# A change to a kernel

A Trainium2 kernel in raw Bass. Each change is traced through the code before it is run; then its result is given, and at the end why.

## The inputs

From the reference program:

~~~python
kernel_name = 'mk_conv_attn_hybrid_d2_conv_nchw512_r2_d289b2'
~~~

The reference program's inputs, by name, type and shape:

~~~text
x: float32 [8, 256, 32, 32]
L0_conv_norm_w: float32 [256]
L0_conv_norm_b: float32 [256]
L0_conv_qkv_w: float32 [768, 256]
L0_conv_qkv_b: float32 [768]
L0_conv_proj_w: float32 [256, 256]
L0_conv_proj_b: float32 [256]
L1_attn_W_K: float32 [256, 256]
L1_attn_b_K: float32 [256]
L1_attn_W_Q: float32 [256, 256]
L1_attn_b_Q: float32 [256]
L1_attn_W_V: float32 [256, 256]
L1_attn_b_V: float32 [256]
L1_attn_W_O: float32 [256, 256]
L1_attn_b_O: float32 [256]
L1_ffn_expert_sel: float32 [32, 256]
L1_ffn_keys: float32 [32, 256, 64]
L1_ffn_values: float32 [32, 64, 256]
~~~

## The kernel

This version passes the check below. Parts that the changes do not touch are left out, as marked.

~~~python
from contextlib import ExitStack
import numpy as np
import concourse.bass as bass
from concourse import mybir
ACT = mybir.ActivationFunctionType
ALU = mybir.AluOpType
AX_X = mybir.AxisListType.X
F32 = mybir.dt.float32
F32R = mybir.dt.float32r
BF16 = mybir.dt.bfloat16
P = 128
HALF = 512
HEADS_PER_GROUP = 4
MASKED = -1.0e30
def spread(main, side):
    out, done = [], 0
    for n, step in enumerate(main):
        out.append(step)
        upto = len(side) * (n + 1) // len(main)
        out += side[done:upto]
        done = upto
    return out
def rows_later(steps, by=2):
    out, held = [], []
    for s in steps:
        if s[0] == "row":
            held.append([s, by])
            continue
        out.append(s)
        for h in held:
            h[1] -= 1
        out += [h[0] for h in held if h[1] == 0]
        held = [h for h in held if h[1] > 0]
    return out + [h[0] for h in held]
class Steps:
    def __init__(self, tiles, halves, channel_tiles, expert_tiles):
        self.tiles, self.halves, self.groups, self.experts = tiles, halves, channel_tiles, expert_tiles
    def qk(self, st, g, halves=None):
        out = []
        for hf in range(self.halves) if halves is None else halves:
            out += [("qk", st, g, "q", hf), ("qk", st, g, "k", hf), ("stack", st, g, hf)]
        return out
    def v(self, st):
        return [("v", st, n) for n in range(self.tiles // 2)]
    def top(self, st, g, hf):
        per_half = self.tiles // self.halves
        key_halves = range(hf + 1) if st else range(self.halves)
        out = []
        for pr in range(HEADS_PER_GROUP // 2):
            for i in range(per_half * hf, per_half * (hf + 1)):
                out += [("top", st, g, pr, i, kh) for kh in key_halves]
            out += [("peak", st, g, pr, hf)] if len(key_halves) > 1 else []
            out += [("row", st, g, pr, hf)]
        return out
    def mix(self, st, g, hf, wide):
        last = self.tiles // self.halves * (hf + 1) if st else self.tiles
        return [("mix", st, g, hf, k, wide) for k in range(last)]
    def out(self, st, hf):
        return [("out", st, hf, ct) for ct in range(self.groups)]
    def first(self):
        return [("stats",), ("gn",), ("split", 0), ("split", 1)] + self.qk(0, 0) + self.v(0)[:2]
    def experts_of(self, tops):
        ups = [("up", hf, j) for hf in range(self.halves) for j in range(self.experts)]
        steps = spread(ups, tops) if tops else ups
        at = steps.index(("up", 0, self.experts - 1)) + 1
        behind = at + 2 if tops else at
        return steps[:at] + [("lower", 0)] + steps[at:behind] + [("down", 0)] + steps[behind:] + [("lower", 1)]
    def batch(self, experts):
        tops = rows_later(self.top(0, 0, 0) + self.top(0, 0, 1) + self.top(0, 1, 0) + self.top(0, 1, 1))
        if experts:
            steps = self.qk(0, 1, [0]) + [("logits",)] + self.v(0)[2:] + self.qk(0, 1, [1]) + [("inputs",)]
            steps += tops[:3] + [("turn",)] + tops[3:10] + self.experts_of(tops[10:])
        else:
            steps = self.v(0)[2:] + self.qk(0, 1) + tops
        a, b, c, d = (self.mix(0, g, hf, True) for hf in (0, 1) for g in (0, 1))
        steps += ([("down", 1)] if experts else []) + a + b[:1] + [("norm", 0, 0, 0), b[1], ("div", 0, 0, 0), b[2], ("fin", 0, 0, 0)] + b[3:]
        steps += c[:1] + [("norm", 0, 1, 0), c[1], ("div", 0, 1, 0), c[2], ("fin", 0, 1, 0), c[3]] + self.out(0, 0)
        steps += [c[4], ("lna", 0, 0), c[5], ("lnb", 0, 0), c[6], c[7], ("parts", 0)]
        steps += d[:1] + [("norm", 0, 0, 1), d[1]] + self.qk(1, 0, [0]) + [("div", 0, 0, 1), d[2], ("fin", 0, 0, 1)]
        t = rows_later(self.top(1, 0, 0))
        steps += d[3:5] + spread(d[5:8] + self.v(1)[:2], t)
        e, f, g, h = (self.mix(1, g, hf, hf == g) for hf in (0, 1) for g in (0, 1))
        t = rows_later(self.top(1, 1, 0))
        steps += e[:1] + [("norm", 0, 1, 1)] + self.qk(1, 1, [0]) + [("div", 0, 1, 1), e[1], e[2], ("fin", 0, 1, 1)]
        steps += [e[3]] + t[:3] + self.out(0, 1) + t[3:8] + [("lna", 0, 1)] + t[8:]
        steps += f[:1] + [("norm", 1, 0, 0), ("lnb", 0, 1), f[1], f[2], ("parts", 1), ("div", 1, 0, 0)]
        steps += self.qk(1, 0, [1]) + [("fin", 1, 0, 0)] + self.v(1)[2:]
        steps += spread([f[3]] + self.qk(1, 1, [1]), rows_later(self.top(1, 0, 1)))
        m = [g[1], ("div", 1, 1, 0), g[2], ("fin", 1, 1, 0)] + g[3:]
        t = rows_later(self.top(1, 1, 1))
        steps += g[:1] + [("norm", 1, 1, 0)] + spread(m[:-1], t[:-1]) + [m[-1], t[-1]]
        steps += h[:1] + [("norm", 1, 0, 1), h[1], ("div", 1, 0, 1), h[2], ("fin", 1, 0, 1), ("stats",), h[3]]
        steps += self.out(1, 0) + [("gn",), h[4], ("lna", 1, 0), h[5], ("split", 0), ("lnb", 1, 0), h[6], h[7]]
        steps += [("norm", 1, 1, 1), ("div", 1, 1, 1)] + self.qk(0, 0, [0]) + [("fin", 1, 1, 1)] + self.v(0)[:2]
        steps += self.out(1, 1)
        steps += [("split", 1), ("lna", 1, 1)] + self.qk(0, 0, [1]) + [("lnb", 1, 1)]
        return steps
    def last(self):
        return [("logits",), ("inputs",), ("turn",)] + self.experts_of([]) + [("down", 1)]
LINKS = {"stats": 3, "gn": 8, "div": 2, "lna": 1, "lnb": 5, "logits": 5}
N_CONSTS = 15
def added_up(s):
    return s[1] == 0 and s[4] < 7
def events(steps):
    kinds = {}
    def add(kind, key):
        kinds.setdefault(kind, {})[key] = len(kinds.get(kind, {})) + 1
    turn = {"one": 0, "two": 0}
    def use(bank, key):
        add(f"{bank}{turn[bank] % 2}", key)
        turn[bank] += 1
    for s in steps:
        kind = s[0]
        add(kind, s)
        if kind in ("gn", "qk", "v", "out", "lna", "lnb", "logits", "turn", "up"):
            use("one", s)
        if kind == "mix":
            for n in range(2 if s[5] else HEADS_PER_GROUP):
                use("two" if s[5] else "one", s + (n,))
        if kind in ("top", "row"):
            use("two", s)
        if kind in ("norm", "down"):
            add("acc", s)
        if kind == "mix" and added_up(s):
            add("add", s)
        if kind in ("split", "parts", "inputs"):
            add("acts", s)
        if kind == "stack":
            add(f"stacks{s[2]}{s[3]}", s[:3])
        for n in range(LINKS.get(kind, 0)):
            add("link", s + (n,))
    return kinds
def kernel_body(nc: bass.Bass, x, mats, vecs, norm_wb, sel_t, experts, out, w_dram):
    B, C, T = x.shape
    E = sel_t.shape[2]
    H = experts.shape[0] * P // E
    CT = C // P
    NH = T // HALF
    TT = T // P
    PH = HALF // P
    G = HEADS_PER_GROUP
    HD = P // G
    MID = 3 * HD
    ET = E * H // P
    EPT = P // H
    RING = 4
    SCALE = float(HD) ** -0.5
    NORM_GROUP = C // 32
    STACK = 16 * 3
    assert NH == 2 and ET * NH % RING == 0 and 4 * C == T
    plan = Steps(TT, NH, CT, ET)
    SECTIONS = {"first": plan.first(), "head": plan.batch(False), "body": plan.batch(True), "last": plan.last()}
    EVENTS = {name: events(steps) for name, steps in SECTIONS.items()}
    BEFORE = {"first": [], "head": ["first"], "body": ["first", "head"], "last": ["first", "head"]}
    class Section:
        def __init__(self, name, it=None):
            self.name, self.it = name, it
            self.steps, self.no = SECTIONS[name], EVENTS[name]
        def total(self, name, kind):
            return len(EVENTS[name].get(kind, {}))
        def value(self, kind, n, each=1):
            n += sum(self.total(b, kind) for b in BEFORE[self.name])
            if self.name == "body":
                return ((self.it - 1) * self.total("body", kind) + n) * each
            if self.name == "last":
                return ((B - 1) * self.total("body", kind) + n) * each
            return n * each
        def any(self, kind, n):
            value = n + sum(self.total(b, kind) for b in BEFORE[self.name])
            return value + ((B - 1) * self.total("body", kind) if self.name == "last" else 0) > 0
        def bank(self, u):
            return next((b, self.no[b][u]) for b in ("one0", "one1", "two0", "two1") if u in self.no.get(b, {}))
    def cols(st, i, kh):
        return min(HALF, P * (i + 1) - HALF * kh) if st else HALF
    def stacked_pairs(j):
        hi_hi, hi_lo, lo_hi = slice(0, 4, 2), slice(0, 4, 3), slice(1, 3, 1)
        return (hi_lo, hi_hi, lo_hi) if j % 2 else (hi_hi, hi_lo, lo_hi)
    def first(st, hf, k):
        return max(0, P * (k - PH * hf)) if st else 0
    def last_tile(st, hf):
        return (PH * (hf + 1) if st else TT) - 1
    def last_mix(sec, s):
        _, st, g, hf = s
        return next(m for m in sec.no["mix"] if m[1:5] == (st, g, hf, last_tile(st, hf)))
    def half(hf):
        return slice(HALF * hf, HALF * hf + HALF)
    with ExitStack() as ctx:
        def sb(name, shape, dt=F32):
            return ctx.enter_context(nc.sbuf_tensor(name, shape, dt))
        def sem(name):
            return ctx.enter_context(nc.semaphore(name))
# ... lines 192 to 214 left out
        probs = sb("probs", [P, 2, G, HALF])
# ... lines 216 to 238 left out
        ps_two = ctx.enter_context(nc.psum_tensor("ps_two", [P, 2, T], F32))
        ps_one = ctx.enter_context(nc.psum_tensor("ps_one", [P, 2, HALF], F32))
        ps_acc = ctx.enter_context(nc.psum_tensor("ps_acc", [P, 2, HALF], F32))
# ... lines 242 to 268 left out
        row_ready = sem("row_ready")
        mixed = sem("mixed")
        added = sem("added")
        acc_read = sem("acc_read")
        out_read = sem("out_read")
# ... lines 274 to 289 left out
        def f(ap):
            return ap.bitcast(F32)
        def run(eng, emit):
            emit(Section("first"), None)
            emit(Section("head"), 0)
            with eng.Fori(1, B) as it:
                emit(Section("body", it), it)
            emit(Section("last"), B)
        block = ctx.enter_context(nc.Block())
        @block.sync
        def _(sp):
# ... lines 301 to 306 left out
            def emit(sec, it):
                def hold(semaphore, kind, n, each=1):
                    sp.wait_ge(semaphore, sec.value(kind, n, each))
                    sp.sem_inc(passed, 1)
                def read(u):
                    b, n = sec.bank(u)
                    hold(bank_read[b], b, n)
                for s in sec.steps:
                    if s[0] == "stack":
# ... lines 316 to 318 left out
                        if st:
                            hold(acc_read, "acc", sec.no["acc"][("norm", 0, g, NH - 1)])
                        elif g == 0 and sec.name != "first":
                            hold(acc_read, "acc", sec.no["acc"][("norm", 1, g, NH - 1)])
                        elif sec.name == "body":
                            hold(acc_read, "acc", 0)
# ... lines 325 to 334 left out
                    if s[0] == "turn":
                        read(s)
                        for i in range(TT):
                            sp.dma_start(w_dram[:, P * i:P * i + P],
                                         w_turn[E * (i % PH):E * (i % PH) + E, i // PH, :]).then_inc(gates_out, 16)
                    if s[0] == "down":
                        hf = s[1]
                        hold(acc_read, "acc", sec.no["acc"][s])
                        where = out[B - 1:B] if sec.name == "last" else out[bass.ds(it - 1, 1)]
                        sp.dma_start(where.rearrange("a (k p) t -> p (a k) t", p=P)[:, :, half(hf)],
                                     x_res[:, :, half(hf)]).then_inc(stored[hf], 16)
            run(sp, emit)
            last = Section("last")
            sp.wait_ge(gates_out, last.value("turn", 1, 16 * TT))
            for hf in range(NH):
                sp.wait_ge(stored[hf], last.value("turn", 1, 16))
        @block.gpsimd
        def _(pool):
# ... lines 353 to 376 left out
            def emit(sec, it):
                def hold(semaphore, kind, n, each=1):
                    pool.wait_ge(semaphore, sec.value(kind, n, each))
                    pool.sem_inc(passed_too, 1)
                def load_expert(m):
                    pool.dma_start(expert_sb[:, m % RING, :], experts[m % ET]).then_inc(expert_in[m % RING], 16)
                def load_gates(m):
                    hf, j = divmod(m, ET)
                    row = w_dram[EPT * j:EPT * j + EPT, half(hf)]
                    pool.dma_start(gate_bc[:, m % RING, :],
                                   bass.AP(row.tensor, row.offset, [[T, EPT], [0, H], [1, HALF]])
                                   ).then_inc(gate_in[m % RING], 16)
                def lower(m, upper_parts, parts, c, lowered):
                    pool.wait_ge(upper_parts, sec.value("up", m + 1))
                    pool.tensor_tensor(parts[:, 2 + m % 2, :], expert_sb[:, m % RING, c:c + C],
                                       f(parts[:, m % 2, :]), ALU.subtract).then_inc(lowered, 1)
                for s in sec.steps:
# ... lines 394 to 407 left out
                    if s[0] == "up":
# ... lines 409 to 412 left out
                        if m + RING < NH * ET:
                            hold(vals_down, "up", m + 1)
                            load_expert(m + RING)
                        if 1 <= m and m - 1 + RING < NH * ET:
                            b, n = sec.bank(("up",) + divmod(m - 1, ET))
                            hold(bank_read[b], b, n)
# ... lines 419 to 421 left out
        def _(pe):
            def split(acc, lhs, rhs, start, stop):
                (lh, ll), (rh, rl) = lhs, rhs
                pe.matmul(acc, lh, rh, start=start, stop=False)
                pe.matmul(acc, lh, rl, start=False, stop=False)
                return pe.matmul(acc, ll, rh, start=False, stop=stop)
            def parts(m, k, lo, hi):
                return w_hi[:, m, k, lo:hi], w_lo[:, m, k, lo:hi]
            def expert(both, m, n):
                return both[:, m % 2, P * n:P * n + P], both[:, 2 + m % 2, P * n:P * n + P]
            def acts(k, lo, hi):
                return act_hi[:, k, lo:hi], act_lo[:, k, lo:hi]
            def emit(sec, it):
                def bank(u):
                    b, n = sec.bank(u)
                    if sec.any(b, n - 1):
                        pe.wait_ge(bank_read[b], sec.value(b, n - 1))
                    return (ps_one if b[:3] == "one" else ps_two)[:, int(b[3]), :]
                def filled(mm, u):
                    mm.then_inc(bank_full[sec.bank(u)[0]], 1)
                def read(u):
                    b, n = sec.bank(u)
                    pe.wait_ge(bank_read[b], sec.value(b, n))
                def times_values(s):
                    _, st, g, hf, k, wide = s
                    a = first(st, hf, k)
                    n = 2 if wide else G
                    read(s + (n - 2,))
                    read(s + (n - 1,))
                    if k == 0:
                        if g == 0:
                            pe.wait_ge(v_ready, sec.value("v", sec.no["v"][("v", st, (last_tile(st, hf) - 1) // 2)]))
                        if sec.any("acc", sec.no["acc"][("norm", st, g, hf)] - 1):
                            pe.wait_ge(acc_read, sec.value("acc", sec.no["acc"][("norm", st, g, hf)] - 1))
                        if sec.any("norm", sec.no["norm"][("norm", st, g, hf)] - 1):
                            pe.wait_ge(out_read, sec.value("norm", sec.no["norm"][("norm", st, g, hf)] - 1))
                    for j in range(G):
                        c = P * g + HD * j
                        mm = pe.matmul(ps_acc[HD * j:HD * j + HD, 0, a:HALF], v_sb[:, k, c:c + HD],
                                       probs[:, sec.no["mix"][s] % 2, j, a:HALF],
                                       start=(k == 0), stop=(k == last_tile(st, hf)))
                    if added_up(s):
                        mm.then_inc(mixed, 1)
                def sums(s):
                    _, st, g, hf, k, wide = s
                    a = first(st, hf, k)
                    last = k == last_tile(st, hf)
                    for j in range(G):
                        mm = pe.matmul(ps_acc[HD * j:HD * j + HD, 1, a:HALF], ones32[:],
                                       probs[:, sec.no["mix"][s] % 2, j, a:HALF],
                                       start=(k == 0 or st == 0), stop=last and st == 1)
                    if st == 0:
                        pe.wait_ge(added, sec.value("add", sec.no["add"][("mix", st, g, hf, k - 1, wide)]))
                        for j in range(G):
                            mm = pe.matmul(ps_acc[HD * j:HD * j + HD, 1, :], ones32[:], psums[:, j, :],
                                           start=False, stop=True)
                    mm.then_inc(mixed, 1)
                def times_down(hf, j):
                    m = hf * ET + j
                    pe.wait_ge(gated_down, sec.value("up", m + 1))
                    pe.wait_ge(vals_down, sec.value("up", m + 1))
                    if j == 0:
                        pe.wait_ge(acc_read, sec.value("acc", sec.no["acc"][("down", hf)] - 1))
                    for ct in range(CT):
                        mm = split(ps_acc[:, ct, :], expert(vals_parts, m, ct), (gated_hi[:, m % 2, :], gated_lo[:, m % 2, :]),
                                   j == 0, j == ET - 1)
                    mm.then_inc(downed, 1)
                for s in sec.steps:
                    kind = s[0]
                    if kind == "gn":
                        pe.wait_ge(gn_stats, sec.value("gn", sec.no["gn"][s]))
                        filled(pe.matmul(bank(s)[:, 0:2 * CT], block_w[:],
                                         small[:, 0, :, :].rearrange("p k s -> p (k s)"),
                                         start=True, stop=True), s)
                    elif kind == "qk":
                        _, st, g, w, hf = s
                        key = ("parts", hf) if st else ("split", hf)
                        if g == 0:
                            pe.wait_ge(acts_lo, sec.value("acts", sec.no["acts"][key]))
                        acc = bank(s)
                        m = 4 * st + "qk".index(w)
                        for k in range(CT):
                            mm = split(acc, parts(m, k, P * g, P * g + P),
                                       acts(k, HALF * hf, HALF * hf + HALF), k == 0, k == CT - 1)
                        filled(mm, s)
                    elif kind == "v":
# ... lines 508 to 515 left out
                    elif kind == "top":
                        _, st, g, pr, i, kh = s
                        heads = (2 * pr, 2 * pr + 1)
                        if i % PH == 0 and kh == 0:
                            for hf in [i // PH] if st else range(NH) if i == 0 else []:
                                n = sec.no[f"stacks{g}{hf}"][("stack", st, g)] if st or g else 0
                                for j in heads:
                                    pe.wait_ge(stacked[g][hf][j], sec.value(f"stacks{g}{hf}", n, STACK))
                        acc = bank(s)
                        n_keys = cols(st, i, kh)
                        diag = st == 1 and i // PH == kh
                        for e, j in enumerate(heads):
                            rows = slice(HD * e, HD * e + HD)
# ... lines 529 to 534 left out
                    elif kind == "row":
# ... lines 536 to 547 left out
                        filled(mm, s)
                    elif kind == "mix":
                        _, st, g, hf, k, wide = s
                        if k == 0:
                            pe.wait_ge(row_ready, sec.value("row", sec.no["row"][("row", st, g, G // 2 - 1, hf)]))
                        a = first(st, hf, k)
                        diag = st == 1 and k >= PH * hf
                        per = 2 if wide else 1
                        for n in range(G // per):
                            if n == 2 and k > 0:
                                times_values(("mix", st, g, hf, k - 1, wide))
                            u = s + (n,)
                            acc = bank(u)
# ... lines 561 to 568 left out
                        if k > 0:
                            if wide:
                                times_values(("mix", st, g, hf, k - 1, wide))
                            if not added_up(("mix", st, g, hf, k - 1, wide)):
                                sums(("mix", st, g, hf, k - 1, wide))
                    elif kind == "norm":
                        _, st, g, hf = s
                        times_values(last_mix(sec, s))
                        sums(last_mix(sec, s))
                    elif kind == "out":
                        _, st, hf, ct = s
                        pe.wait_ge(att_lo, sec.value("fin", sec.no["fin"][("fin", st, CT - 1, hf)]))
                        acc = bank(s)
                        for k in range(CT):
# ... lines 583 to 615 left out
                    elif kind == "up":
# ... lines 617 to 625 left out
                        if j > 1:
                            times_down(hf, j - 2)
                    elif kind == "down":
                        times_down(s[1], ET - 2)
                        times_down(s[1], ET - 1)
            pe.wait_ge(consts, N_CONSTS)
            pe.wait_ge(fills, 2)
            pe.wait_ge(weights_hi, 1)
            pe.wait_ge(weights_lo, 1)
            run(pe, emit)
        @block.scalar
        def _(act):
            act.preload_act_table_set("natural_log_exp_and_others")
            staged = probs[:, :, :, :].rearrange("p a g t -> p (a g t)")
            act.wait_ge(weights_in, 64)
            act.copy(w_hi[:, :, :, :].rearrange("p m k c -> p (m k c)"), staged).then_inc(weights_hi, 1)
            act.wait_ge(weights_lo, 1)
            def emit(sec, it):
                def full(u):
                    b, n = sec.bank(u)
                    act.wait_ge(bank_full[b], sec.value(b, n))
                    return (ps_one if b[:3] == "one" else ps_two)[:, int(b[3]), :]
                def read(u):
                    b, n = sec.bank(u)
                    act.wait_ge(bank_read[b], sec.value(b, n))
                def done(ins, u):
                    ins.then_inc(bank_read[sec.bank(u)[0]], 1)
                def logarithms():
                    return sec.value("gn", gn_seen) + sec.value("lnb", lnb_seen) + sec.value("div", div_seen)
                def inverse_root(out_, var, ready):
                    act.activation(out_, var, ACT.Ln).then_inc(logged, 1)
                    act.wait_ge(logged, logarithms())
                    act.activation(out_, out_, ACT.Exp, scale=-0.5).then_inc(ready, 1)
                def upper_keys(m):
                    r = m % RING
                    act.wait_ge(expert_in[r], (sec.value("turn", 0) * (NH * ET // RING) + m // RING + 1) * 16)
                    act.copy(keys_parts[:, m % 2, :], expert_sb[:, r, 0:C]).then_inc(keys_up, 1)
                gn_seen = lnb_seen = div_seen = 0
                adds_seen = []
                for s in sec.steps:
                    kind = s[0]
                    if kind == "gn":
                        gn_seen += 1
                        act.wait_ge(gn_var, sec.value("gn", gn_seen))
                        inverse_root(small[:, 5, :, 0], small[:, 4, :, 0], gn_root)
                    elif kind == "split":
                        hf = s[1]
                        act.wait_ge(xt_ready, sec.value("split", sec.no["split"][s]))
                        if sec.name != "first":
                            read(("out", 1, hf, CT - 1))
                        act.copy(act_hi[:, :, half(hf)], xt[:, :, :]).then_inc(acts_hi, 1)
                    elif kind == "qk":
                        _, st, g, w, hf = s
                        acc = full(s)
                        if w == "q":
                            other = 1 - g
                            n = {(0, 0): 2, (0, 1): 0, (1, 0): 1, (1, 1): 1}[(st, g)] if sec.name != "first" else 0
                            for j in range(G):
                                if sec.any(f"stacks{other}{hf}", n):
                                    act.wait_ge(stacked[other][hf][j], sec.value(f"stacks{other}{hf}", n, STACK))
                        m = 4 * st + "qk".index(w)
                        act.activation(nat[:, 2 * "qk".index(w), half(hf)], acc, ACT.Identity,
                                       bias=bias[:, m, g:g + 1]).then_inc(nat_hi_ready, 1)
                    elif kind == "v":
                        _, st, n = s
                        done(act.copy(v_sb[:, 2 * n:2 * n + 2, :].rearrange("p i c -> p (i c)"), full(s)), s)
                        b, number = sec.bank(s)
                        act.wait_ge(bank_read[b], sec.value(b, number))
                        act.sem_inc(v_ready, 1)
                    elif kind == "row":
                        _, st, g, pr, hf = s
                        b, n = sec.bank(s)
                        acc = full(s).rearrange("p (e t) -> p e t", e=2)
                        done(act.copy(q_st[MID:MID + 1, g, 2 * pr:2 * pr + 2, half(hf)], acc[MID:MID + 1, :, :]), s)
                        act.wait_ge(bank_read[b], sec.value(b, n))
                        act.sem_inc(row_ready, 1)
                    elif kind == "mix":
                        _, st, g, hf, k, wide = s
                        a = first(st, hf, k)
                        n = sec.no["mix"][s]
                        if sec.any("mix", n - 2):
                            act.wait_ge(mixed, sec.value("mix", n - 2))
                        if len(adds_seen) > 1 and sec.any("add", adds_seen[-2]):
                            act.wait_ge(added, sec.value("add", adds_seen[-2]))
                        adds_seen.append(sec.no["add"].get(s, adds_seen[-1] if adds_seen else 0))
                        if n <= 2 and sec.name == "body":
                            act.wait_ge(acc_read, sec.value("acc", sec.no["acc"][("down", NH - 1)]))
                        per = 2 if wide else 1
                        for i in range(G // per):
                            acc = full(s + (i,)).rearrange("p (g t) -> p g t", g=per)
                            done(act.activation(probs[:, n % 2, per * i:per * i + per, a:HALF], acc[:, :, a:HALF],
                                                ACT.Exp, scale=SCALE), s + (i,))
                    elif kind == "norm":
                        _, st, g, hf = s
                        act.wait_ge(mixed, sec.value("mix", sec.no["mix"][last_mix(sec, s)]))
                        if sec.any("norm", sec.no["norm"][s] - 1):
                            act.wait_ge(att_ready, sec.value("div", sec.no["norm"][s] - 1))
                        act.copy(o_sb[:], ps_acc[:, 0, :]).then_inc(out_read, 1)
                    elif kind == "div":
                        _, st, g, hf = s
                        if sec.any("lnb", lnb_seen):
                            act.wait_ge(xn_ready, sec.value("lnb", lnb_seen))
                        div_seen += 1
                        act.wait_ge(acc_read, sec.value("acc", sec.no["acc"][("norm",) + s[1:]]))
                        act.activation(rstd[:], rsum[:], ACT.Ln).then_inc(logged, 1)
                        act.wait_ge(logged, logarithms())
                        act.activation(rstd[:], rstd[:], ACT.Exp, scale=-1.0).then_inc(inverse, 1)
                    elif kind == "fin":
                        _, st, g, hf = s
                        act.wait_ge(att_ready, sec.value("div", sec.no["norm"][("norm",) + s[1:]]))
                        act.activation(act_hi[:, g, half(hf)], rsum[:], ACT.Identity,
                                       bias=bias[:, 4 * st + 2, g:g + 1]).then_inc(att_hi, 1)
                    elif kind == "lna":
                        _, ln, hf = s
                        read(s)
                        n = lnb_seen
                        if sec.any("lnb", n):
                            act.wait_ge(squared_read, sec.value("lnb", n))
                        act.activation(squares[:, :, :], xn[:, :, half(hf)], ACT.Square).then_inc(squared, 1)
                    elif kind == "lnb":
                        _, ln, hf = s
                        lnb_seen += 1
                        read(s)
                        if sec.any("lnb", lnb_seen - 1):
                            act.wait_ge(xn_ready, sec.value("lnb", lnb_seen - 1))
                        act.wait_ge(att_ready, sec.value("div", div_seen))
                        inverse_root(rstd[:], var_sb[:], ln_root)
                    elif kind == "parts":
# ... lines 754 to 783 left out
        def _(dve):
# ... lines 785 to 795 left out
            def emit(sec, it):
                def full(u):
                    b, n = sec.bank(u)
                    dve.wait_ge(bank_full[b], sec.value(b, n))
                    return (ps_one if b[:3] == "one" else ps_two)[:, int(b[3]), :]
                def read(u):
                    b, n = sec.bank(u)
                    dve.wait_ge(bank_read[b], sec.value(b, n))
                def done(ins, u):
                    ins.then_inc(bank_read[sec.bank(u)[0]], 1)
                def lower(m):
                    dve.wait_ge(gated_up, sec.value("up", m + 1))
                    dve.tensor_tensor(gated_lo[:, m % 2, :], gated[:, m % RING, :], f(gated_hi[:, m % 2, :]), ALU.subtract).then_inc(gated_down, 1)
                links = [0]
                def link(ins):
                    links[0] += 1
                    ins.then_inc(linked, 1)
                    dve.wait_ge(linked, sec.value("link", links[0]))
                def refine(y, var, tmp):
                    link(dve.tensor_tensor(tmp, var, y, ALU.mult))
                    link(dve.tensor_tensor(tmp, tmp, y, ALU.mult))
                    link(dve.tensor_scalar(tmp, tmp, -0.5, 1.5, ALU.mult, ALU.add))
                    link(dve.tensor_tensor(y, y, tmp, ALU.mult))
                for s in sec.steps:
                    kind = s[0]
                    if kind == "stats":
# ... lines 822 to 832 left out
                        dve.tensor_tensor(small[:, 0, :, 1], small[:, 1, :, 0], mv[:, :, 1],
                                          ALU.add).then_inc(gn_stats, 1)
                    elif kind == "gn":
                        n = sec.no["gn"][s]
# ... lines 837 to 840 left out
                        link(dve.tensor_tensor(small[:, 3, :, 1], small[:, 2, :, 1], small[:, 3, :, 0],
                                               ALU.subtract))
                        dve.tensor_scalar(small[:, 4, :, 0], small[:, 3, :, 1], 1e-5, None,
                                          ALU.add).then_inc(gn_var, 1)
                        dve.wait_ge(gn_root, sec.value("gn", n))
                        refine(small[:, 5, :, 0], small[:, 4, :, 0], small[:, 5, :, 1])
# ... lines 847 to 854 left out
                    elif kind == "split":
                        hf = s[1]
                        n = sec.no["split"][s]
                        if sec.any("acts", sec.no["acts"][s] - 1):
                            dve.wait_ge(acts_lo, sec.value("acts", sec.no["acts"][s] - 1))
                        for k in range(CT):
                            ins = dve.tensor_scalar(xt[:, k, :], x_in[:, k, half(hf)], small[:, 6, k, 0:1],
                                                    small[:, 7, k, 0:1], ALU.mult, ALU.add)
                        ins.then_inc(xt_ready, 1)
                        dve.wait_ge(xt_ready, sec.value("split", n))
                        dve.wait_ge(acts_hi, sec.value("acts", sec.no["acts"][s]))
                        dve.tensor_tensor(act_lo[:, :, half(hf)], xt[:, :, :], f(act_hi[:, :, half(hf)]),
                                          ALU.subtract).then_inc(acts_lo, 1)
                    elif kind == "qk":
                        _, st, g, w, hf = s
                        m, n = 4 * st + "qk".index(w), 2 * "qk".index(w)
                        acc = full(s)
                        dve.wait_ge(nat_hi_ready, sec.value("qk", sec.no["qk"][s]))
                        done(dve.scalar_tensor_tensor(out=nat[:, n + 1, half(hf)], in0=acc, scalar=bias[:, m, g:g + 1],
                                                      in1=f(nat[:, n, half(hf)]), op0=ALU.add,
                                                      op1=ALU.subtract), s)
                    elif kind == "top":
                        _, st, g, pr, i, kh = s
                        acc = full(s).rearrange("p (e t) -> p e t", e=2)
                        if i % PH == 0 and kh == 0:
                            row = sec.no["row"][("row", st, g, pr, i // PH)] - G // 2
                            if sec.any("row", row):
                                dve.wait_ge(row_ready, sec.value("row", row))
                        done(dve.reduce_max(tops[:, kh, 2 * pr:2 * pr + 2, i], acc[:, :, 0:cols(st, i, kh)], AX_X), s)
                    elif kind == "peak":
                        _, st, g, pr, hf = s
                        heads, tiles = slice(2 * pr, 2 * pr + 2), slice(PH * hf, PH * hf + PH)
                        for kh in range(NH):
                            read(("top", st, g, pr, PH * hf + PH - 1, kh))
                        dve.tensor_tensor(tops[:, 0, heads, tiles], tops[:, 0, heads, tiles],
                                          tops[:, 1, heads, tiles], ALU.max).then_inc(peaked, 1)
                    elif kind == "mix" and added_up(s):
                        _, st, g, hf, k, wide = s
                        n = sec.no["add"][s]
                        for u in range(2 if wide else G):
                            read(s + (u,))
                        if k == 0:
                            if sec.any("mix", sec.no["mix"][s] - 1):
                                dve.wait_ge(mixed, sec.value("mix", sec.no["mix"][s] - 1))
                            dve.tensor_copy(psums, probs[:, sec.no["mix"][s] % 2, :, :]).then_inc(added, 1)
                        else:
                            dve.wait_ge(added, sec.value("add", n - 1))
                            dve.tensor_tensor(psums, psums, probs[:, sec.no["mix"][s] % 2, :, :], ALU.add).then_inc(added, 1)
                    elif kind == "norm":
                        _, st, g, hf = s
                        dve.wait_ge(mixed, sec.value("mix", sec.no["mix"][last_mix(sec, s)]))
                        if sec.any("fin", sec.no["norm"][s] - 1):
                            dve.wait_ge(att_lo, sec.value("fin", sec.no["norm"][s] - 1))
                        dve.tensor_copy(rsum[:], ps_acc[:, 1, :]).then_inc(acc_read, 1)
                    elif kind == "div":
                        _, st, g, hf = s
                        dve.wait_ge(inverse, sec.value("div", sec.no["div"][s]))
                        link(dve.tensor_tensor(rsum[:], rsum[:], rstd[:], ALU.mult))
                        link(dve.scalar_tensor_tensor(out=rsum[:], in0=rsum[:], scalar=-2.0, in1=rstd[:],
                                                      op0=ALU.add, op1=ALU.mult))
                        dve.wait_ge(out_read, sec.value("div", sec.no["div"][s]))
                        dve.scalar_tensor_tensor(out=rsum[:], in0=o_sb[:], scalar=-1.0, in1=rsum[:],
                                                 op0=ALU.mult, op1=ALU.mult).then_inc(att_ready, 1)
                    elif kind == "fin":
                        _, st, g, hf = s
                        n = sec.no["fin"][s]
                        dve.wait_ge(att_ready, sec.value("div", n))
                        dve.wait_ge(att_hi, sec.value("fin", n))
                        dve.scalar_tensor_tensor(out=act_lo[:, g, half(hf)], in0=rsum[:],
                                                 scalar=bias[:, 4 * st + 2, g:g + 1],
                                                 in1=f(act_hi[:, g, half(hf)]),
                                                 op0=ALU.add, op1=ALU.subtract).then_inc(att_lo, 1)
                    elif kind == "out":
                        _, st, hf, ct = s
                        acc = full(s)
                        before = x_res if st else x_in
                        if st == 0 and sec.name == "body":
                            dve.wait_ge(stored[hf], sec.value("turn", 1, 16))
                        done(dve.scalar_tensor_tensor(out=x_res[:, ct, half(hf)], in0=acc,
                                                      scalar=bias[:, 4 * st + 3, ct:ct + 1],
                                                      in1=before[:, ct, half(hf)], op0=ALU.add, op1=ALU.add), s)
                    elif kind == "lna":
                        _, ln, hf = s
# ... lines 938 to 942 left out
                    elif kind == "lnb":
                        _, ln, hf = s
                        acc = full(s)
                        done(dve.tensor_scalar(var_sb[:], acc, 1e-5, None, ALU.add), s)
                        read(s)
                        n = sec.no["lnb"][s]
# ... lines 949 to 960 left out
                    elif kind == "logits":
                        read(s)
                        link(dve.tensor_scalar(w_tok, w_tok, 1.0, None, ALU.add))
                        link(dve.reciprocal(pad_sel[:, :, 0:E], w_tok))
                        dve.sem_inc(passed, 1)
# ... lines 966 to 989 left out
                    elif kind == "lower":
                        lower((s[1] + 1) * ET - 1)
                    elif kind == "down":
                        hf = s[1]
                        dve.wait_ge(downed, sec.value("up", (hf + 1) * ET))
                        dve.tensor_tensor(x_res[:, 0, half(hf)], ps_acc[:, 0, :], x_res[:, 0, half(hf)], ALU.add)
                        dve.tensor_tensor(x_res[:, 1, half(hf)], ps_acc[:, 1, :], x_res[:, 1, half(hf)],
                                          ALU.add).then_inc(acc_read, 1)
                assert links[0] == len(sec.no.get("link", {})), (sec.name, links[0])
            run(dve, emit)
def next_batch(it, batches):
    return it + 1 if isinstance(it, int) else (it + 1) % batches
def kernel(**inputs):
# ... lines 1003 to 1006 left out
    T = Hh * Ww
    CT = C // P
# ... lines 1009 to 1017 left out
    E, _, H = keys.shape
    ET = E * H // P
    def by_partition(m):
        return np.moveaxis(m.reshape(m.shape[:-1] + (CT, P)), -1, 0)
# ... lines 1022 to 1033 left out
    args = [nc.dram_tensor(n, v.shape, mybir.dt.from_np(v.dtype), kind="ExternalInput").ap()
            for n, v in arrays.items()]
    out = nc.dram_tensor("out_dram", (B, C, T), F32, kind="ExternalOutput").ap()
    w_dram = nc.dram_tensor("gates_dram", (E, T), F32, kind="Internal").ap()
# ... lines 1038 to 1041 left out
~~~

## The check

Each version is built for the chip and then run in the instruction-level simulator with its race detector on. The run must end, and the outputs must be finite and agree with the reference within bounds. A version can fail by a data race, a semaphore race, a deadlock, NaN or inf, wrong values, a read of memory that it has not written, or a refusal by the build. The simulator fills memory that was never written with NaN and refuses most reads of bytes that still belong to an earlier tile.

## Change 1, to the kernel above

~~~diff
--- before.py
+++ after.py
@@ -73,7 +73,7 @@
         else:
             steps = self.v(0)[2:] + self.qk(0, 1) + tops
         a, b, c, d = (self.mix(0, g, hf, True) for hf in (0, 1) for g in (0, 1))
-        steps += ([("down", 1)] if experts else []) + a + b[:1] + [("norm", 0, 0, 0), b[1], ("div", 0, 0, 0), b[2], ("fin", 0, 0, 0)] + b[3:]
+        steps += a[:1] + ([("down", 1)] if experts else []) + a[1:] + b[:1] + [("norm", 0, 0, 0), b[1], ("div", 0, 0, 0), b[2], ("fin", 0, 0, 0)] + b[3:]
         steps += c[:1] + [("norm", 0, 1, 0), c[1], ("div", 0, 1, 0), c[2], ("fin", 0, 1, 0), c[3]] + self.out(0, 0)
         steps += [c[4], ("lna", 0, 0), c[5], ("lnb", 0, 0), c[6], c[7], ("parts", 0)]
         steps += d[:1] + [("norm", 0, 0, 1), d[1]] + self.qk(1, 0, [0]) + [("div", 0, 0, 1), d[2], ("fin", 0, 0, 1)]
@@ -97,10 +97,10 @@
         return steps
     def last(self):
         return [("logits",), ("inputs",), ("turn",)] + self.experts_of([]) + [("down", 1)]
+def added_up(s):
+    return s[1] == 0 and s[4] in (1, 2, 4, 6)
 LINKS = {"stats": 3, "gn": 8, "div": 2, "lna": 1, "lnb": 5, "logits": 5}
 N_CONSTS = 15
-def added_up(s):
-    return s[1] == 0 and s[4] < 7
 def events(steps):
     kinds = {}
     def add(kind, key):
@@ -114,6 +114,8 @@
         add(kind, s)
         if kind in ("gn", "qk", "v", "out", "lna", "lnb", "logits", "turn", "up"):
             use("one", s)
+        if kind == "mix" and added_up(s):
+            add("add", s)
         if kind == "mix":
             for n in range(2 if s[5] else HEADS_PER_GROUP):
                 use("two" if s[5] else "one", s + (n,))
@@ -121,8 +123,6 @@
             use("two", s)
         if kind in ("norm", "down"):
             add("acc", s)
-        if kind == "mix" and added_up(s):
-            add("add", s)
         if kind in ("split", "parts", "inputs"):
             add("acts", s)
         if kind == "stack":
@@ -469,8 +469,8 @@
                     for j in range(G):
                         mm = pe.matmul(ps_acc[HD * j:HD * j + HD, 1, a:HALF], ones32[:],
                                        probs[:, sec.no["mix"][s] % 2, j, a:HALF],
-                                       start=(k == 0 or st == 0), stop=last and st == 1)
-                    if st == 0:
+                                       start=(k == 0), stop=last and st == 1)
+                    if last and st == 0:
                         pe.wait_ge(added, sec.value("add", sec.no["add"][("mix", st, g, hf, k - 1, wide)]))
                         for j in range(G):
                             mm = pe.matmul(ps_acc[HD * j:HD * j + HD, 1, :], ones32[:], psums[:, j, :],
@@ -661,7 +661,6 @@
                     act.wait_ge(expert_in[r], (sec.value("turn", 0) * (NH * ET // RING) + m // RING + 1) * 16)
                     act.copy(keys_parts[:, m % 2, :], expert_sb[:, r, 0:C]).then_inc(keys_up, 1)
                 gn_seen = lnb_seen = div_seen = 0
-                adds_seen = []
                 for s in sec.steps:
                     kind = s[0]
                     if kind == "gn":
@@ -705,9 +704,9 @@
                         n = sec.no["mix"][s]
                         if sec.any("mix", n - 2):
                             act.wait_ge(mixed, sec.value("mix", n - 2))
-                        if len(adds_seen) > 1 and sec.any("add", adds_seen[-2]):
-                            act.wait_ge(added, sec.value("add", adds_seen[-2]))
-                        adds_seen.append(sec.no["add"].get(s, adds_seen[-1] if adds_seen else 0))
+                        older = ("mix", st, g, hf, k - 2, wide)
+                        if older in sec.no["add"]:
+                            act.wait_ge(added, sec.value("add", sec.no["add"][older]))
                         if n <= 2 and sec.name == "body":
                             act.wait_ge(acc_read, sec.value("acc", sec.no["acc"][("down", NH - 1)]))
                         per = 2 if wide else 1
@@ -889,13 +888,12 @@
                         dve.tensor_tensor(tops[:, 0, heads, tiles], tops[:, 0, heads, tiles],
                                           tops[:, 1, heads, tiles], ALU.max).then_inc(peaked, 1)
                     elif kind == "mix" and added_up(s):
-                        _, st, g, hf, k, wide = s
                         n = sec.no["add"][s]
-                        for u in range(2 if wide else G):
+                        for u in range(2 if s[5] else G):
                             read(s + (u,))
-                        if k == 0:
-                            if sec.any("mix", sec.no["mix"][s] - 1):
-                                dve.wait_ge(mixed, sec.value("mix", sec.no["mix"][s] - 1))
+                        if s[4] == 1:
+                            if sec.any("mix", sec.no["mix"][s] - 2):
+                                dve.wait_ge(mixed, sec.value("mix", sec.no["mix"][s] - 2))
                             dve.tensor_copy(psums, probs[:, sec.no["mix"][s] % 2, :, :]).then_inc(added, 1)
                         else:
                             dve.wait_ge(added, sec.value("add", n - 1))
~~~

### Trace

**1. The diff, hunk by hunk.**
- `batch`: `("down", 1)` moves from before `a` to after `a[0]`. This touches the order of `ps_acc`, `acc_read` and `downed`.
- `added_up` is true for st = 0 and k in (1, 2, 4, 6), where it was k < 7. This touches `psums`, `added`, and who increments `mixed`.
- `events`: the "add" count moves within the loop body; it has its own kind.
- `sums`: `start=(k == 0)`, and the `psums` matmuls run only at `last and st == 0`. This touches `ps_acc` bank 1.
- ACT: `adds_seen` is removed. The wait on `added` now uses the key `("mix", st, g, hf, k - 2, wide)`. This touches the two `probs` slots.
- DVE: the copy into `psums` happens at k = 1 and waits for `mixed` at mix number minus 2.

**2. Does moving `("down", 1)` deadlock?**
In the body, ACT at `a[0]` (n = 1) waits for `acc_read` at the count of `("down", 1)`, which DVE gives in its `down` step, now later in the list. DVE does nothing at `a[0]`, because k = 0 is no longer `added_up`, so it goes straight to `down`.
PE at `a[0]` fills two `ps_two` banks whose earlier readers belong to tops and rows. It skips `times_values` since k = 0, and then issues `times_down` for the last two experts. Those need `gated_down` and `vals_down`, whose events come from earlier "up" and "lower" steps. The producer of `vals_down` is not printed, but its count is unchanged.
DVE then sees `downed`, increments `acc_read`, and ACT proceeds. PE needs ACT's work of `a[0]` only at `a[1]`. No cycle appears.

**3. Does `a[0]` on PE touch what `down` uses?**
The `mix` matmul output comes from `bank(u)`, and wide uses "two", so it is `ps_two`; `down` uses `ps_acc`. The first `ps_acc` write of `a` is `times_values` in `a[1]`, where `pe.wait_ge(acc_read, ...("norm", st, g, hf)] - 1)` covers `("down", 1)`. The "acc" numbers keep their order, because no norm lies between the old place and the new one.

**4. Sums and accumulation.**
For st = 0, `sums` is called for k = 0, 3, 5, 7. At k = 0, `start` is true, once per 32-partition quadrant j. The Trainium skill's PSUM page gives the cleared region as bank × quadrants written, so the four j do not disturb each other, and values in bank 0 are separate. k = 3 and 5 accumulate; k = 7 accumulates and adds `psums`, which holds k = 1 + 2 + 4 + 6. All eight tiles are counted once.
The overwrite at k = 0 follows `times_values(k=0)` on the same queue, which waited for `acc_read` of the previous norm or down, so DVE has read bank 1.
The key for the wait at k = 7 is k - 1 = 6, which is in "add". For st = 1 the flags are as before.

**5. Count of `mixed`.**
For k in (1, 2, 4, 6), `times_values` increments; otherwise `sums` does. There is one increment per mix, issued in mix order: a6 in step `a[7]`, a7 at `norm`, b0 in `b[1]`. The count holds.

**6. `psums` overwritten while PE still reads it?**
At b1 (number 10 in the section), DVE waits for `mixed` at 8, which is a7. Its increment sits on the last `psums` matmul. That closes it. Within a group, each add waits for `added` at n - 1.

**7. `probs` slots against DVE reads.**
ACT writes `probs[n % 2]`, so it must follow every reader of mix n - 2. PE is covered by `mixed` at n - 2. DVE also reads `probs` for k in (1, 2, 4, 6), and needs the `added` wait.
- k = 3: `older` is k = 1, in "add", waited for.
- k = 4: `older` is k = 2, waited for. k = 6 and k = 8 would pair with 4 and 6, but k = 8 does not exist in the group.
- k = 5 and 7: `older` is 3 and 5, read by PE alone, and `mixed` comes from `sums`.
- k = 1 of the next group: n - 2 is the old k = 7, PE alone.
- k = 0 of the next group: n - 2 is the old k = 6, which DVE reads. But `older` has k - 2 = -2, and that key is not in "add". No wait on `added` is issued.
In the old code `adds_seen[-2]` crossed the group border and named exactly that add.

**8. Does another line order it?**
Take the head section: a0..a7 are mixes 1 to 8, b0 is mix 9. a6 is number 7, slot 1; b0 also has slot 1.
DVE at a6 reads the a6 banks' `bank_read`, waits for the previous add, then runs `dve.tensor_tensor(psums, psums, probs[:, 1, :, :], ALU.add).then_inc(added, 1)`.
ACT at a7 waits for `mixed` at 6 (a5, incremented by `sums` without a wait on `added`, because it is not last). At b0 it waits for `mixed` at 7, incremented by `times_values(a6)` on PE, which waits only for `bank_read` of a6's uses, given by ACT.
ACT at b0 also waits for `bank_full` of b0. PE fills those after `row_ready`, from ACT, and after `bank_read` of a7's uses, from ACT. PE's wait on `added` for a6 is in `sums(a7)`, which runs at `("norm", 0, 0, 0)`, after the step `b[:1]`.
So the last DVE progress that ACT is known to have seen is the add for a4, through the wait at a6. Nothing orders DVE's read for a6 with ACT's write for b0.

**9. Could a step between a6 and b0 add an order?**
The list is `a[1:] + b[:1]`, so a6, a7, b0 follow each other directly. ACT has no other step there. The same holds for b7 followed by c0.
In time, DVE's add has 4 × 512 fp32 elements with two tensor inputs, and ACT's a7 exponentials cover the same count, so the margin rests on engine speed and DVE's backlog alone.

**10. Weighing.**
The deadlock, accumulation and `psums` questions close. The first fault is the missing `added` wait at k = 0 of a group: ACT's exponentials for b0 would write `probs` slot 1 while DVE's add for a6 may still read it, first in the head section. The pair is unordered on every run, so the race detector should report a data race even if the values happen to come out right.

Verdict before the run: it fails with a data race (chance of passing: 5 in 100).

### Result

The version failed with a data race.

~~~text
RaceCondition: Single-core race (core 0)
WRITE(probs) without proper synchronization with prior op READ(probs) which is DVE instruction #113, but this WRITE is only synchronized with DVE instructions through #112.
Prior Instruction I-9539 : DVE TensorTensor wait:S[added]>=3 out=[dt.float32@expert_sb_set:[[2048, 128], [1, 2048]]] in=[dt.float32@expert_sb_set:[[2048, 128], [1, 2048]], dt.float32@probs_set+2048:[[4096, 128], [1, 2048]]] op=AluOpType.add  update:S[added]++1
Current Instruction I-7000 : ACT Activation wait:S[two0_full]>=45 out=[dt.float32@probs_set+2048:[[4096, 128], [1, 1024]]] in=[dt.float32@ps_two_set:[[2048, 128], [1, 1024]], 0, 0.1767766952966369, 0] func=ActivationFunctionType.Exp  update:S[two0_read]++1
~~~

## Trying a fix

Steps 7 and 8 found it: the DVE TensorTensor waiting `added` >= 3 is a6's add, the fourth, reading slot 1 (`probs_set+2048`). The ACT Exp waiting `two0_full` >= 45 is b0's write. A repair can look up mix n - 2 by number; c0, d0 and e0 share the slip.

~~~diff
--- before.py
+++ after.py
@@ -705,5 +705,5 @@
                         if sec.any("mix", n - 2):
                             act.wait_ge(mixed, sec.value("mix", n - 2))
-                        older = ("mix", st, g, hf, k - 2, wide)
+                        older = next((m for m in sec.no["mix"] if sec.no["mix"][m] == n - 2), None)
                         if older in sec.no["add"]:
                             act.wait_ge(added, sec.value("add", sec.no["add"][older]))
~~~

Each reuse of a `probs` slot now waits for the add of mix n - 2, across group borders too. At n of 1 or 2 the older mix is an st = 1 mix of the previous section, or none, so no add is missed. DVE's add needs only earlier ACT and PE work, so no cycle is expected. The risk is a hidden fault in left-out lines, since `psums` lies in `expert_sb_set` and `down` has moved. Chance of passing: 86 in 100.

The patched version passed the check.

The run confirms the race is gone and shows no second fault in the simulator; the patched version was not run on a chip. The patch cures the fault: `added` is awaited whenever mix n - 2 has an add. It gives up only the unsafe overlap of `Exp` with that add and keeps the change. The same line adds the missing wait at c0, d0 and e0. At e0 the missing wait left no race: ACT's last `row` step before e0 waits for a bank that PE fills only after `bank_read` of `top` banks, which DVE reads after its add for d6. Whether d0 raced rests partly on ACT's `parts` step, which is left out. The forecast's risk about `expert_sb_set` was a guess at left-out lines.

## Why change 1 failed

The write of `probs[n % 2]` for mix n must follow every reader of mix n - 2. PE and DVE both read it, and `mixed` of an `added_up` mix comes from `times_values`, so it vouches for PE alone. Before the change, `adds_seen[-2]` crossed group borders and covered DVE.

The Trainium skill's overview says engines synchronise only through semaphores, so the hazard is real on a chip; whether the sums come out wrong there was not run.

The trace in hindsight. Steps 7 and 8 decided it and hold. Step 2 rested on the unprinted producer of `vals_down`. The message shows `psums` lying in `expert_sb_set`, an overlap set up in left-out lines that step 6 did not weigh. The patched version's pass bears out, in the simulator only, the moved `down`, the new accumulation flags and the `psums` reuse, all run together.

To carry over. When a wait on a double-buffer slot's earlier reader is rewritten from a running history to a key built from the loop index, check the first trips of each group, where the slot's previous user belongs to the group before.
